# A change to a kernel

A Trainium2 kernel in Tile for eight cores. Each change is traced through the code before it is run; then its result is given, and at the end why.

## The inputs

From the reference program:

~~~python
kernel_name = 'mk_flamingo_gated_d1_seqx_r8_0335cd'
~~~

The reference program's inputs, by name, type and shape, before any split over the cores:

~~~text
x: bfloat16 [4, 256, 256]
ctx_512: bfloat16 [4, 256, 64]
g_xattn: bfloat16 [1]
g_ffn: bfloat16 [1]
L0_xattn_W0: bfloat16 [8, 64, 32]
L0_xattn_a_self0: bfloat16 [8, 32]
L0_xattn_a_neigh0: bfloat16 [8, 32]
L0_xattn_b0: bfloat16 [8, 32]
L0_xattn_W1: bfloat16 [8, 256, 32]
L0_xattn_a_self1: bfloat16 [8, 32]
L0_xattn_a_neigh1: bfloat16 [8, 32]
L0_xattn_b1: bfloat16 [8, 32]
L0_ffn_w_router: bfloat16 [8, 256]
L0_ffn_wg: bfloat16 [8, 640, 256]
L0_ffn_wu: bfloat16 [8, 640, 256]
L0_ffn_wd: bfloat16 [8, 256, 640]
L0_ffn_sg: bfloat16 [2, 640, 256]
L0_ffn_su: bfloat16 [2, 640, 256]
L0_ffn_sd: bfloat16 [2, 256, 640]
~~~

## The kernel

This version passes the check below.

~~~python
import contextlib
import concourse.bass as bass
from concourse import mybir
from concourse.replica_groups import get_cc_xor_peer_info
from concourse.masks import make_identity
BF = mybir.dt.bfloat16
F32 = mybir.dt.float32
A = mybir.AluOpType
AF = mybir.ActivationFunctionType
AX = mybir.AxisListType
ET = mybir.EngineType
ALL8 = [list(range(8))]
BATCH = ("core_a", "core_b")
CHIP = ("core_a", "core_b", "hbm")
EPS = 1e-05
BIG = 1e10
def input_shard_spec():
    return {
        "x": (BATCH, "hbm", None),
        "ctx_512": (BATCH, None, None),
        "L0_ffn_wg": (CHIP, None, None),
        "L0_ffn_wu": (CHIP, None, None),
        "L0_ffn_wd": (CHIP, None, None),
    }
def kernel(tc, ins, outs):
    nc = tc.nc
    P = 128
    ins = {k: v[tuple(slice(None) for _ in v.shape)] for k, v in ins.items()}
    out = outs[0][:, :, :]
    x, ctx = ins["x"], ins["ctx_512"]
    es = contextlib.ExitStack()
    with es:
        sb = es.enter_context(tc.sbuf_pool(name="sb", bufs=1))
        wk = es.enter_context(tc.sbuf_pool(name="wk", bufs=3))
        gat = contextlib.ExitStack()
        ps_w = gat.enter_context(tc.psum_pool(name="ps_w", bufs=1))
        ps_e = gat.enter_context(tc.psum_pool(name="ps_e", bufs=3))
        ps_t = gat.enter_context(tc.psum_pool(name="ps_t", bufs=2))
        ps_o = gat.enter_context(tc.psum_pool(name="ps_o", bufs=2))
        def flat(ap):
            return ap.flatten()
        ctx_n = sb.tile([P, 2, 64], BF, name="ctx_n")
        W0r = sb.tile([64, 256], BF, name="W0r")
        ar0 = sb.tile([4, P], BF, name="ar0")
        ar1 = sb.tile([4, P], BF, name="ar1")
        xs = sb.tile([P, 256], BF, name="xs")
        nc.sync.dma_start(out=ctx_n[:], in_=ctx[0].rearrange("(c p) f -> p c f", p=P))
        nc.scalar.dma_start(out=xs[:], in_=x[0])
        nc.sync.dma_start(out=W0r[:].rearrange("f (h o) -> f h o", h=8), in_=ins["L0_xattn_W0"].rearrange("h f o -> f h o"))
        nc.sync.dma_start(out=ar0[0:2], in_=flat(ins["L0_xattn_a_self0"]).rearrange("(c p) -> c p", p=P))
        nc.sync.dma_start(out=ar0[2:4], in_=flat(ins["L0_xattn_a_neigh0"]).rearrange("(c p) -> c p", p=P))
        warm = sb.tile([1, 1], F32, name="warm")
        nc.vector.memset(warm[:], 0.0)
        nc.scalar.activation(warm[:], warm[:], AF.Exp)
        b0r = sb.tile([1, 256], BF, name="b0r")
        b1r = sb.tile([1, 256], BF, name="b1r")
        nc.sync.dma_start(out=b0r[:], in_=flat(ins["L0_xattn_b0"]).unsqueeze(0))
        pid = nc.sync.partition_id()
        q4 = nc.sync.snap((pid & 3) * P)
        rq = nc.sync.snap((pid & 4) * 160 + (pid & 3) * P)
        rL = nc.sync.snap((pid & 4) * 160 + (pid & 3) * 32 + 512)
        jr = nc.sync.snap((pid & 4) * 64)
        W1r = sb.tile([P, 2, 256], BF, name="W1r")
        for c in range(2):
            nc.sync.dma_start(out=W1r[:, c].rearrange("p (h o) -> p h o", h=8),
                              in_=ins["L0_xattn_W1"][:, c * P:(c + 1) * P, :].rearrange("h p o -> p h o"))
        nc.sync.dma_start(out=ar1[0:2], in_=flat(ins["L0_xattn_a_self1"]).rearrange("(c p) -> c p", p=P))
        nc.sync.dma_start(out=ar1[2:4], in_=flat(ins["L0_xattn_a_neigh1"]).rearrange("(c p) -> c p", p=P))
        gts = sb.tile([P, 2], BF, name="gts")
        nc.sync.dma_start(out=gts[:, 0:1], in_=ins["g_xattn"].unsqueeze(0).to_broadcast([P, 1]))
        nc.sync.dma_start(out=gts[:, 1:2], in_=ins["g_ffn"].unsqueeze(0).to_broadcast([P, 1]))
        nc.sync.dma_start(out=b1r[:], in_=flat(ins["L0_xattn_b1"]).unsqueeze(0))
        sg_n = sb.tile([P, 256], BF, name="sg_n")
        su_n = sb.tile([P, 256], BF, name="su_n")
        sgL_n = sb.tile([32, 256], BF, name="sgL_n")
        suL_n = sb.tile([32, 256], BF, name="suL_n")
        sd_n = sb.tile([P, 2, P], BF, name="sd_n")
        for nat, natL, nm in ((sg_n, sgL_n, "L0_ffn_sg"), (su_n, suL_n, "L0_ffn_su")):
            nc.sync.dma_start(out=nat[:], in_=ins[nm].rearrange("j i h -> (j i) h")[bass.ds(rq, P), :])
            nc.sync.dma_start(out=natL[:], in_=ins[nm].rearrange("j i h -> (j i) h")[bass.ds(rL, 32), :])
        nc.sync.dma_start(out=sd_n[:], in_=ins["L0_ffn_sd"].rearrange("j h i -> (j h) i")[bass.ds(jr, 256), bass.ds(q4, P)].rearrange("(c p) i -> p c i", p=P))
        wg_n = sb.tile([P, 5, 256], BF, name="wg_n")
        wu_n = sb.tile([P, 5, 256], BF, name="wu_n")
        wd_n = sb.tile([P, 2, 640], BF, name="wd_n")
        sdL_n = sb.tile([P, 2, 2, P], BF, name="sdL_n")
        wr_n = sb.tile([8, 256], BF, name="wr_n")
        nc.sync.dma_start(out=wg_n[:], in_=ins["L0_ffn_wg"][0].rearrange("(b p) h -> p b h", p=P))
        nc.sync.dma_start(out=wu_n[:], in_=ins["L0_ffn_wu"][0].rearrange("(b p) h -> p b h", p=P))
        nc.sync.dma_start(out=wd_n[:], in_=ins["L0_ffn_wd"][0].rearrange("(c p) i -> p c i", p=P))
        for j in range(2):
            nc.sync.dma_start(out=sdL_n[:, j], in_=ins["L0_ffn_sd"][j, :, 512:640].rearrange("(c p) i -> p c i", p=P))
        nc.sync.dma_start(out=wr_n[:], in_=ins["L0_ffn_w_router"])
        ident = sb.tile([P, P], BF, name="ident")
        make_identity(nc, ident[:])
        mhalf = sb.tile([P, 1], F32, name="mhalf")
        nc.gpsimd.memset(mhalf[:], -0.5)
        hsel = sb.tile([P, 2, 8], F32, name="hsel")
        nc.gpsimd.memset(hsel[:], 1.0)
        nc.gpsimd.affine_select(out=hsel[:], in_=hsel[:], pattern=[[P, 2], [-32, 8]], compare_op=A.is_ge,
                                fill=0.0, base=0, channel_multiplier=1)
        nc.gpsimd.affine_select(out=hsel[:], in_=hsel[:], pattern=[[-P, 2], [32, 8]], compare_op=A.is_ge,
                                fill=0.0, base=31, channel_multiplier=-1)
        ones_r = sb.tile([1, P], BF, name="ones_r")
        nc.gpsimd.memset(ones_r[:], 1.0)
        ft0 = sb.tile([P, 2, 8, 33], BF, name="ft0")
        nc.gpsimd.memset(ft0[:, :, :, 32:33], 1.0)
        ft1 = sb.tile([P, 2, 8, 33], BF, name="ft1")
        nc.gpsimd.memset(ft1[:, :, :, 32:33], 1.0)
        ppar = nc.gpsimd.snap((nc.gpsimd.partition_id() & 1) * P)
        tpar = nc.tensor.snap((nc.tensor.partition_id() & 1) * P)
        low = sb.tile([P, 8, 8], F32, name="low")
        ebase = sb.tile([P, 8], F32, name="ebase")
        man = tc.manual_schedule(engines={ET.PE, ET.Activation, ET.DVE})
        with man:
            def cols_of(ar, name):
                t = ps_o.tile([P, 4], BF, name=name + "p", tag="o")
                nc.tensor.transpose(t[:], ar[:], ident[0:4, 0:4])
                acol = sb.tile([P, 2, 2, 8], BF, name=name)
                def mul():
                    nc.vector.tensor_tensor(out=acol[:].rearrange("p c t h -> p t c h"),
                                            in0=t[:].rearrange("p (t c) -> p t c", t=2).unsqueeze(3).to_broadcast([P, 2, 2, 8]),
                                            in1=hsel[:].unsqueeze(1).to_broadcast([P, 2, 2, 8]), op=A.mult)
                return acol, mul
            st1 = sb.tile([P, 6], F32, name="st1")
            mv1 = sb.tile([P, 2], F32, name="mv1")
            rstd1 = sb.tile([P, 1], F32, name="rstd1")
            M0 = sb.tile([P, 256], F32, name="M0")
            M1 = sb.tile([P, 256], F32, name="M1")
            ctxT = sb.tile([64, 256], BF, name="ctxT")
            W0T = sb.tile([P, 2, 64], BF, name="W0T")
            ws0 = sb.tile([64, 2, 8], BF, name="ws0")
            pt = ps_t.tile([64, 256], BF, name="pt", tag="pT")
            for c in range(2):
                nc.tensor.transpose(pt[:, c * P:(c + 1) * P], ctx_n[:, c, :], ident[:])
            nc.vector.tensor_copy(ctxT[:], pt[:])
            nc.vector.bn_stats(out=st1[:], in_=xs[:])
            nc.vector.bn_aggr(out=mv1[:], in_=st1[:])
            nc.vector.tensor_scalar(out=rstd1[:], in0=mv1[:, 1:2], scalar1=EPS, scalar2=None, op0=A.add)
            nc.gpsimd.tensor_tensor(out=rstd1[:], in0=rstd1[:], in1=mhalf[:], op=A.pow)
            pw0 = ps_t.tile([P, 2, 64], BF, name="pw0", tag="pT")
            for c in range(2):
                nc.tensor.transpose(pw0[:, c, :], W0r[:, c * P:(c + 1) * P], ident[0:64, 0:64])
            nc.scalar.copy(W0T[:], pw0[:])
            acol0, mul0 = cols_of(ar0, "acol0")
            mul0()
            pws = ps_o.tile([64, 16], F32, name="pws", tag="o")
            for c in range(2):
                nc.tensor.matmul(pws[:], lhsT=W0T[:, c, :], rhs=acol0[:, c].rearrange("p t h -> p (t h)"), start=(c == 0), stop=(c == 1))
            nc.vector.tensor_scalar(out=ws0[:].rearrange("p t h -> p (t h)"), in0=pws[:], scalar1=0.2, scalar2=None, op0=A.mult)
            nc.vector.tensor_scalar(out=M0[:], in0=xs[:], scalar1=mv1[:, 0:1], scalar2=rstd1[:], op0=A.subtract, op1=A.mult)
            nc.vector.tensor_scalar(out=M0[:], in0=M0[:], scalar1=1.0, scalar2=BIG, op0=A.subtract, op1=A.mult)
            def score_psum(p):
                return ps_e.tile([P, 2, 256], F32, name="pe")
            def self_scores(n_ch, own, ws, name):
                t = ps_w.tile([P, 8], F32, name=name + "p", tag="w")
                for c in range(n_ch):
                    nc.tensor.matmul(t[:], lhsT=own(c), rhs=ws(c), start=(c == 0), stop=(c == n_ch - 1))
                s = sb.tile([P, 8], F32, name=name)
                nc.vector.tensor_scalar(out=s[:], in0=t[:], scalar1=4.0, scalar2=None, op0=A.mult)
                return s
            def layer(pes, s4, biased, M, ft, tail, dve_heads, slot, last_scores):
                r, rM, z, nm, al, pT, aT, o = [{} for _ in range(8)]
                def R(h):
                    r[h] = wk.tile([P, 256], F32, name="r", bufs=4)
                    kw = dict(bias=s4[:, h:h + 1]) if h // 2 in biased else {}
                    nc.scalar.activation(r[h][:], pes[h // 2][:, h % 2], AF.Relu, scale=4.0, **kw)
                def m(h):
                    rM[h] = wk.tile([P, 256], F32, name="rM", bufs=4)
                    eng = nc.vector if h in dve_heads else nc.gpsimd
                    eng.tensor_tensor(out=rM[h][:], in0=r[h][:], in1=M[:], op=A.add)
                def T(h):
                    z[h] = wk.tile([P, 256], F32, name="z", bufs=4)
                    nm[h] = wk.tile([P, 1], F32, name="nm", bufs=4)
                    nc.vector.tensor_tensor_reduce(out=z[h][:], in0=pes[h // 2][:, h % 2], in1=rM[h][:], scale=-1.0, scalar=3.0e38,
                                                   op0=A.add, op1=A.min, accum_out=nm[h][:])
                def E(h):
                    al[h] = wk.tile([P, 256], BF, name="al", bufs=4)
                    nc.scalar.activation(al[h][:], z[h][:], AF.Exp, bias=nm[h][:], scale=-1.0)
                def F(h):
                    if h % 2 == 0:
                        pT[h // 2] = ps_t.tile([P, 2, 2, P], BF, name="pT")
                    for mc in range(2):
                        nc.tensor.transpose(pT[h // 2][:, h % 2, mc, :], al[h][:, mc * P:(mc + 1) * P], ident[:])
                def C(p):
                    aT[p] = wk.tile([P, 2, 2, P], BF, name="aT")
                    nc.vector.tensor_copy(aT[p][:], pT[p][:])
                def X(p):
                    if p % 2 == 0:
                        o[p // 2] = ps_o.tile([P, 4, 33], F32, name="o")
                    for j in range(2):
                        h = 2 * p + j
                        for mc in range(2):
                            nc.tensor.matmul(o[p // 2][:, h % 4, :], lhsT=aT[p][:, j, mc, :], rhs=ft[:, mc, h, :],
                                             start=(mc == 0), stop=(mc == 1))
                def part(half):
                    return o[half]
                R(0); R(1); m(0); R(2); T(0); m(1); R(3); m(2); E(0); F(0); T(1); m(3)
                pes.append(last_scores())
                slot(0)
                R(4); E(1); F(1); T(2); m(4); R(5); T(3); m(5); C(0); X(0); E(2); F(2); R(6); m(6); T(4); E(3); F(3)
                R(7); m(7); T(5); C(1); X(1); E(4); F(4); T(6); E(5); F(5)
                slot(1)
                E(6)
                t0 = tail(0, o[0])
                next(t0)
                T(7)
                C(2); X(2); F(6); E(7); F(7)
                slot(2)
                next(t0, None)
                C(3); X(3)
                slot(3)
                for _ in tail(1, o[1]):
                    pass
            def elu_parts(o, bias):
                rd = wk.tile([P, 4], F32, name="rd")
                nc.vector.reciprocal(rd[:], o[:, :, 32])
                v = wk.tile([P, 4, 32], F32, name="v")
                nc.vector.tensor_tensor(out=v[:], in0=o[:, :, 0:32], in1=rd[:].unsqueeze(2).to_broadcast([P, 4, 32]), op=A.mult)
                vf = v[:].rearrange("p h o -> p (h o)")
                ev = wk.tile([P, P], F32, name="ev")
                nc.scalar.activation(ev[:], vf, AF.Exp)
                rv = wk.tile([P, P], F32, name="rv")
                nc.vector.tensor_scalar(out=rv[:], in0=vf, scalar1=0.0, scalar2=bias, op0=A.max, op1=A.subtract)
                return ev, rv
            def feats(lhs, n_ch, rhs, brow, ft, m, copy):
                pf = ps_w.tile([P, 8, 32], F32, name="pf", tag="w")
                for c in range(n_ch):
                    nc.tensor.matmul(pf[:], lhsT=lhs(c, m), rhs=rhs(c), start=(c == 0), stop=False)
                nc.tensor.matmul(pf[:], lhsT=ones_r[:], rhs=brow[:], start=False, stop=True)
                copy(ft[:, m, :, 0:32], pf[:])
            dcopy = nc.vector.tensor_copy
            acopy = nc.scalar.copy
            def scores0(p):
                pe = score_psum(p)
                nc.tensor.matmul(pe[:], lhsT=ctxT[:, bass.ds(tpar, P)],
                                 rhs=ws0[:, 0, 2 * p:2 * p + 2].unsqueeze(2).to_broadcast([64, 2, 256]), start=True, stop=False)
                for j in range(2):
                    h = 2 * p + j
                    nc.tensor.matmul(pe[:, j, :], lhsT=ws0[:, 1, h:h + 1].to_broadcast([64, P]),
                                     rhs=ctxT[:], start=False, stop=(j == 1))
                return pe
            f0 = lambda m: feats(lambda c, m: ctxT[:, m * P:(m + 1) * P], 1, lambda c: W0r[:], b0r, ft0, m, acopy)
            pes0 = [scores0(0)]
            f0(0)
            pes0.append(scores0(1))
            f0(1)
            pes0.append(scores0(2))
            nc.gpsimd.tensor_copy(M1[:, 0:P], M0[:, bass.ds(ppar, P)])
            nc.gpsimd.tensor_copy(M1[:, P:256], M0[:, bass.ds(nc.gpsimd.snap(P - ppar), P)])
            h_n = sb.tile([P, 2, P], BF, name="h_n")
            hT = sb.tile([P, 2, P], BF, name="hT")
            hTp = sb.tile([P, 2, P], BF, name="hTp")
            shT = sb.tile([P, 2, 2, 160], BF, name="shT")
            sdT = sb.tile([P, 256], BF, name="sdT")
            ws1 = sb.tile([P, 2, 2, 8], BF, name="ws1")
            W1T = sb.tile([P, 2, 256], BF, name="W1T")
            tg = sb.tile([P, 2], F32, name="tg")
            xmt = sb.tile([P, 256], F32, name="xmt")
            def tail0(half, o):
                ev, rv = elu_parts(o, 1.0)
                yield
                nc.vector.scalar_tensor_tensor(out=h_n[:, half], in0=ev[:], scalar=1.0, in1=rv[:], op0=A.min, op1=A.add)
                hp = ps_t.tile([P, P], BF, name="hp", tag="pT")
                nc.tensor.transpose(hp[:], h_n[:, half], ident[:])
                nc.vector.tensor_copy(hT[:, half], hp[:])
            pend = []
            def slot0(i):
                if i == 0:
                    t = ps_w.tile([P, 2, 256], BF, name="tw1", tag="w")
                    for d in range(2):
                        for c in range(2):
                            nc.tensor.transpose(t[:, d, c * P:(c + 1) * P], W1r[:, c, d * P:(d + 1) * P], ident[:])
                    pend.append(t)
                elif i == 1:
                    nc.vector.tensor_copy(W1T[:], pend.pop()[:])
                elif i == 2:
                    acol1, mul1 = cols_of(ar1, "acol1")
                    mul1()
                    t = ps_w.tile([P, 2, 16], F32, name="tws1", tag="w")
                    for c in range(2):
                        for d in range(2):
                            nc.tensor.matmul(t[:, c, :], lhsT=W1T[:, d, c * P:(c + 1) * P], rhs=acol1[:, d].rearrange("p t h -> p (t h)"),
                                             start=(d == 0), stop=(d == 1))
                    nc.vector.tensor_scalar(out=ws1[:].rearrange("p c t h -> p c (t h)"), in0=t[:], scalar1=0.2, scalar2=None, op0=A.mult)
                else:
                    ts = ps_w.tile([P, 2, 2, 160], BF, name="ts", tag="w")
                    for i, (nat, natL) in enumerate(((sg_n, sgL_n), (su_n, suL_n))):
                        for k in range(2):
                            nc.tensor.transpose(ts[:, i, k, 0:P], nat[:, k * P:(k + 1) * P], ident[:])
                            nc.tensor.transpose(ts[:, i, k, P:160], natL[:, k * P:(k + 1) * P], ident[0:32, 0:32])
                    pend.append(ts)
            layer(pes0, None, (), M0, ft0, tail0, (0, 1), slot0, lambda: scores0(3))
            with tc.collective(replica_groups=ALL8, shared_outs=[hTp[:]], sems=1, stream="pair", alternate_barrier_sems=True) as cc:
                for arm in tc.SwitchCoreId([ET.Pool], n=128):
                    peer = get_cc_xor_peer_info(arm.logical, 1)
                    cc.remote_dma(hTp[:], hT[:], remote_sem=cc.sems[0], pid=peer.peer_pid,
                                  routing_id=peer.peer_routing_id, dma_engine_mask=peer.peer_dma_mask)
                cc.wait_inc(cc.sems[0], 16, acquire=[hTp[:]])
            def nb(i):
                return (hT, hTp)[i]
            def scores1(pe, p, side):
                for j in range(2):
                    h = 2 * p + j
                    for c in range(2):
                        nc.tensor.matmul(pe[:, j, side * P:(side + 1) * P], lhsT=ws1[:, c, 1, h:h + 1].to_broadcast([P, P]),
                                         rhs=nb(side)[:, c, :], start=(c == 0), stop=(c == 1))
            nc.scalar.copy(shT[:], pend.pop()[:])
            pes1 = [score_psum(p) for p in range(3)]
            s41 = self_scores(2, lambda c: hT[:, c, :], lambda c: ws1[:, c, 0], "s41")
            for p in range(3):
                scores1(pes1[p], p, 0)
            f1 = lambda m, copy: feats(lambda c, m: nb(m)[:, c, :], 2, lambda c: W1r[:, c], b1r, ft1, m, copy)
            f1(0, acopy)
            td = ps_t.tile([P, 256], BF, name="td", tag="pT")
            for c in range(2):
                nc.tensor.transpose(td[:, c * P:(c + 1) * P], sd_n[:, c, :], ident[:])
            nc.scalar.activation(tg[:], gts[:], AF.Tanh)
            nc.scalar.copy(sdT[:], td[:])
            for p in range(3):
                scores1(pes1[p], p, 1)
            nc.gpsimd.tensor_scalar(out=xmt[:], in0=xs[:], scalar1=tg[:, 0:1], scalar2=None, op0=A.subtract)
            shA = sb.tile([P, 8, 640], BF, name="shA")
            shB = sb.tile([P, 8, 256], BF, name="shB")
            x1 = sb.tile([P, 256], F32, name="x1")
            st2 = sb.tile([P, 2, 6], F32, name="st2")
            wgT = sb.tile([P, 2, 640], BF, name="wgT")
            wuT = sb.tile([P, 2, 640], BF, name="wuT")
            wdT = sb.tile([P, 5, 256], BF, name="wdT")
            sdLT = sb.tile([P, 2, 256], BF, name="sdLT")
            def turn_gu(nat, T, k):
                t = ps_w.tile([P, 640], BF, name="tw", tag="w")
                for b in range(5):
                    nc.tensor.transpose(t[:, b * P:(b + 1) * P], nat[:, b, k * P:(k + 1) * P], ident[:])
                return lambda copy: copy(T[:, k, :], t[:])
            def turn_d(c):
                t = ps_w.tile([P, 5, P], BF, name="tv", tag="w")
                for b in range(5):
                    nc.tensor.transpose(t[:, b, :], wd_n[:, c, b * P:(b + 1) * P], ident[:])
                return lambda copy: copy(wdT[:, :, c * P:(c + 1) * P], t[:])
            def turn_dl():
                t = ps_w.tile([P, 2, 256], BF, name="tl", tag="w")
                for j in range(2):
                    for c in range(2):
                        nc.tensor.transpose(t[:, j, c * P:(c + 1) * P], sdL_n[:, j, c, :], ident[:])
                return lambda copy: copy(sdLT[:], t[:])
            def slot1(i):
                if i == 0:
                    f1(1, dcopy)
                    pend.append(turn_gu(wg_n, wgT, 0))
                elif i == 1:
                    pend.pop()(dcopy)
                    pend.append(turn_gu(wg_n, wgT, 1))
                elif i == 2:
                    pend.pop()(dcopy)
                    pend.append(turn_gu(wu_n, wuT, 0))
                else:
                    pend.pop()(acopy)
            def tail1(half, o):
                hs = slice(half * P, (half + 1) * P)
                ev, rv = elu_parts(o, 0.0)
                yield
                s1 = wk.tile([P, P], F32, name="s1")
                nc.vector.scalar_tensor_tensor(out=s1[:], in0=ev[:], scalar=1.0, in1=rv[:], op0=A.min, op1=A.add)
                nc.vector.scalar_tensor_tensor(out=x1[:, hs], in0=s1[:], scalar=tg[:, 0:1], in1=xmt[:, hs], op0=A.mult, op1=A.add)
                nc.vector.bn_stats(out=st2[:, half], in_=x1[:, hs])
            def last1():
                pe = score_psum(3)
                for side in range(2):
                    scores1(pe, 3, side)
                return pe
            for dst, src in ((shA, shT[:].rearrange("p a k i -> p (a k i)")), (shB, sdT[:])):
                with tc.collective(replica_groups=ALL8, shared_outs=[dst[:]], sems=1, stream="w" + dst.name) as cc:
                    inc = cc.remote_dma_broadcast_einops(dst[:], src, remote_sem=cc.sems[0], repeat="R p f -> S p R f")
                    cc.wait_inc(cc.sems[0], inc, acquire=[dst[:]])
            layer(pes1, s41, (0, 1, 2, 3), M1, ft1, tail1, (0,), slot1, last1)
            nc.gpsimd.memset(low[:], 1.0)
            nc.gpsimd.affine_select(out=low[:], in_=low[:], pattern=[[1, 8], [-1, 8]], compare_op=A.is_gt,
                                    fill=0.0, base=0, channel_multiplier=0)
            nc.gpsimd.memset(ebase[:], 2.718281828459045)
            shL = sb.tile([P, 2, 4, 4, 32], BF, name="shL")
            for j in range(2):
                nc.gpsimd.tensor_copy(shL[:, j].rearrange("p q r i -> p r q i"),
                                      shA[:, 4 * j:4 * j + 4, :].rearrange("p r (q i) -> p r q i", q=4)[:, :, :, P:160])
            mv2 = sb.tile([P, 2], F32, name="mv2")
            rstd2 = sb.tile([P, 1], F32, name="rstd2")
            nc.vector.bn_aggr(out=mv2[:], in_=st2[:])
            nc.vector.tensor_scalar(out=rstd2[:], in0=mv2[:, 1:2], scalar1=EPS, scalar2=None, op0=A.add)
            nc.gpsimd.tensor_tensor(out=rstd2[:], in0=rstd2[:], in1=mhalf[:], op=A.pow)
            nc.scalar.activation(warm[:], warm[:], AF.Silu)
            turn_gu(wu_n, wuT, 1)(acopy)
            turn_d(0)(acopy)
            xh = sb.tile([P, 256], BF, name="xh")
            nc.vector.tensor_scalar(out=xh[:], in0=x1[:], scalar1=mv2[:, 0:1], scalar2=rstd2[:], op0=A.subtract, op1=A.mult)
            px = ps_t.tile([P, 2, P], BF, name="px", tag="pT")
            for c in range(2):
                nc.tensor.transpose(px[:, c, :], xh[:, c * P:(c + 1) * P], ident[:])
            x2T = sb.tile([P, 2, P], BF, name="x2T")
            nc.vector.tensor_copy(x2T[:], px[:])
            xf = sb.tile([P, 256], F32, name="xf")
            nc.vector.tensor_scalar(out=xf[:], in0=x1[:], scalar1=mv2[:, 0:1], scalar2=rstd2[:], op0=A.subtract, op1=A.mult)
            xl = sb.tile([P, 256], BF, name="xl")
            nc.vector.tensor_tensor(out=xl[:], in0=xf[:], in1=xh[:], op=A.subtract)
            pxl = ps_t.tile([P, 2, P], BF, name="pxl", tag="pT")
            for c in range(2):
                nc.tensor.transpose(pxl[:, c, :], xl[:, c * P:(c + 1) * P], ident[:])
            x2L = sb.tile([P, 2, P], BF, name="x2L")
            nc.vector.tensor_copy(x2L[:], pxl[:])
            pw = ps_o.tile([P, 2, 8], BF, name="pw", tag="o")
            for c in range(2):
                nc.tensor.transpose(pw[:, c, :], wr_n[:, c * P:(c + 1) * P], ident[0:8, 0:8])
            wrT = sb.tile([P, 2, 8], BF, name="wrT")
            nc.vector.tensor_copy(wrT[:], pw[:])
            pl = ps_o.tile([P, 8], F32, name="pl", tag="o")
            for i, t in enumerate([x2T, x2L]):
                for c in range(2):
                    nc.tensor.matmul(pl[:], lhsT=t[:, c, :], rhs=wrT[:, c, :], start=(i == 0 and c == 0), stop=(i == 1 and c == 1))
            nl = sb.tile([P, 8], F32, name="nl")
            nc.vector.tensor_scalar(out=nl[:], in0=pl[:], scalar1=-1.0, scalar2=None, op0=A.mult)
            turn_d(1)(acopy)
            turn_dl()(acopy)
        xg = sb.tile([P, 8, 2, P], BF, name="xg")
        with tc.collective(replica_groups=ALL8, shared_outs=[xg[:]], sems=1) as cc:
            inc = cc.remote_dma_broadcast_einops(xg[:], x2T[:], remote_sem=cc.sems[0], repeat="R p k t -> S p R k t")
            cc.wait_inc(cc.sems[0], inc, acquire=[xg[:]])
        gat.close()
        sc = sb.tile([P, 8], F32, name="sc")
        nc.gpsimd.tensor_tensor(out=sc[:], in0=ebase[:], in1=nl[:], op=A.pow)
        nc.vector.tensor_scalar(out=sc[:], in0=sc[:], scalar1=1.0, scalar2=None, op0=A.add)
        nc.vector.reciprocal(sc[:], sc[:])
        mine = sc[:].unsqueeze(2).to_broadcast([P, 8, 8])
        them = sc[:].unsqueeze(1).to_broadcast([P, 8, 8])
        eq = sb.tile([P, 8, 8], F32, name="eq")
        gt = sb.tile([P, 8, 8], F32, name="gt")
        nc.vector.tensor_tensor(out=eq[:], in0=them, in1=mine, op=A.is_equal)
        nc.vector.tensor_tensor(out=gt[:], in0=them, in1=mine, op=A.is_gt)
        nc.vector.tensor_tensor(out=eq[:], in0=eq[:], in1=low[:], op=A.mult)
        nc.vector.tensor_tensor(out=gt[:], in0=gt[:], in1=eq[:], op=A.add)
        rank = sb.tile([P, 8], F32, name="rank")
        nc.vector.tensor_reduce(out=rank[:], in_=gt[:], axis=AX.X, op=A.add)
        cw = sb.tile([P, 8], F32, name="cw")
        nc.vector.scalar_tensor_tensor(out=cw[:], in0=rank[:], scalar=1.5, in1=sc[:], op0=A.is_lt, op1=A.mult)
        csum = sb.tile([P, 1], F32, name="csum")
        nc.vector.tensor_reduce(out=csum[:], in_=cw[:], axis=AX.X, op=A.add)
        nc.vector.reciprocal(csum[:], csum[:])
        comb = sb.tile([P, 8], F32, name="comb")
        nc.vector.tensor_scalar(out=comb[:], in0=cw[:], scalar1=csum[:], scalar2=None, op0=A.mult)
        diag = sb.tile([P, 8, P], BF, name="diag")
        nc.gpsimd.tensor_tensor(out=diag[:], in0=ident[:].unsqueeze(1).to_broadcast([P, 8, P]),
                                in1=comb[:].unsqueeze(2).to_broadcast([P, 8, P]), op=A.mult)
        ps_g = es.enter_context(tc.psum_pool(name="ps_g", bufs=1))
        ps_y = es.enter_context(tc.psum_pool(name="ps_y", bufs=1))
        py = ps_y.tile([P, 256], F32, name="py", tag="y10")
        prev = None
        n_done = 0
        def sdown(blocks, act, first, last):
            for i, b in enumerate(blocks):
                rhs = shB[:, b, :] if b < 8 else sdLT[:, b - 8, :]
                nc.tensor.matmul(py[:], lhsT=act[:, i * P:(i + 1) * P], rhs=rhs,
                                 start=(first and i == 0), stop=(last and i == len(blocks) - 1))
        for blocks in ((0, 1, 2, 3), (4, 5, 6, 7), (8, 9)):
            n = len(blocks) * P
            pg = ps_g.tile([P, 512], F32, name="pg", tag="pg%d" % (n_done % 2))
            pu = ps_g.tile([P, 512], F32, name="pu", tag="pu%d" % (n_done % 2))
            n_done += 1
            for a, dst in ((0, pg), (1, pu)):
                for i, b in enumerate(blocks):
                    for k in range(2):
                        o0 = (a * 2 + k) * 160
                        if b < 8:
                            lhs = shA[:, b, o0:o0 + P]
                        else:
                            lhs = shL[:, b - 8, a * 2 + k].rearrange("p r i -> p (r i)")
                        nc.tensor.matmul(dst[:, i * P:(i + 1) * P], lhsT=lhs, rhs=x2T[:, k, :], start=(k == 0), stop=(k == 1))
            sg = wk.tile([P, 512], BF, name="sg")
            nc.scalar.activation(sg[:, 0:n], pg[:, 0:n], AF.Silu)
            act = wk.tile([P, 512], BF, name="acts")
            nc.vector.tensor_tensor(out=act[:, 0:n], in0=pu[:, 0:n], in1=sg[:, 0:n], op=A.mult)
            if prev is not None:
                sdown(*prev, first=(prev[0][0] == 0), last=False)
            prev = (blocks, act)
        sdown(*prev, first=False, last=True)
        xsh = sb.tile([P, 256], F32, name="xsh")
        nc.vector.scalar_tensor_tensor(out=xsh[:], in0=py[:], scalar=tg[:, 1:2], in1=x1[:], op0=A.mult, op1=A.add)
        acts = sb.tile([P, 2, 5, 512], BF, name="acts_all")
        po = [[ps_y.tile([P, 4, P], F32, name="po%d%d" % (f, h), tag="y%d%d" % (f, h)) for h in range(2)] for f in range(2)]
        def down(f, hf, b):
            for t in range(4):
                nc.tensor.matmul(po[f][hf][:, t, :], lhsT=acts[:, hf, b, t * P:(t + 1) * P],
                                 rhs=wdT[:, b, f * P:(f + 1) * P], start=(b == 0 and t == 0), stop=(b == 4 and t == 3))
        prev = None
        for hf in range(2):
            for b in range(5):
                pg = ps_g.tile([P, 512], F32, name="pg", tag="pg%d" % (n_done % 2))
                pu = ps_g.tile([P, 512], F32, name="pu", tag="pu%d" % (n_done % 2))
                n_done += 1
                for dst, T in ((pg, wgT), (pu, wuT)):
                    for k in range(2):
                        nc.tensor.matmul(dst[:], lhsT=T[:, k, b * P:(b + 1) * P], rhs=xg[:, 4 * hf:4 * hf + 4, k, :],
                                         start=(k == 0), stop=(k == 1))
                sg = wk.tile([P, 512], BF, name="sg")
                nc.scalar.activation(sg[:], pg[:], AF.Silu)
                nc.vector.tensor_tensor(out=acts[:, hf, b, :], in0=pu[:], in1=sg[:], op=A.mult)
                if prev is not None:
                    down(0, *prev)
                prev = (hf, b)
        down(0, *prev)
        yr = [[sb.tile([P, 8, P], BF, name="yr%d" % f) for f in range(2)]][0]
        fall = [sb.tile([P, 8, P], BF, name="fall%d" % f) for f in range(2)]
        ysend = [sb.tile([P, 8, P], BF, name="ysend%d" % f) for f in range(2)]
        def send(f):
            ea = nc.scalar.copy(ysend[f][:, 0:4], po[f][0][:])
            eb = nc.vector.tensor_copy(ysend[f][:, 4:8], po[f][1][:])
            with tc.collective(replica_groups=ALL8, shared_outs=[yr[f][:]], sems=1, stream="y%d" % f) as cc:
                inc = cc.remote_dma_broadcast_einops(yr[f][:], ysend[f][:], remote_sem=cc.sems[0], rearrange="R p (S) f -> S p (R) f")
                cc.wait_inc(cc.sems[0], inc, acquire=[yr[f][:]])
        def finish(f):
            ys = ps_g.tile([P, P], F32, name="ys", tag="pg%d" % f)
            for e in range(8):
                nc.tensor.matmul(ys[:], lhsT=diag[:, e, :], rhs=yr[f][:, e, :], start=(e == 0), stop=(e == 7))
            fin = wk.tile([P, P], BF, name="fin")
            nc.vector.scalar_tensor_tensor(out=fin[:], in0=ys[:], scalar=tg[:, 1:2], in1=xsh[:, f * P:(f + 1) * P], op0=A.mult, op1=A.add)
            with tc.collective(replica_groups=ALL8, shared_outs=[fall[f][:]], sems=1, stream="f%d" % f) as cc:
                inc = cc.remote_dma_broadcast_einops(fall[f][:], fin[:], remote_sem=cc.sems[0], repeat="R p f -> S p R f")
                cc.wait_inc(cc.sems[0], inc, acquire=[fall[f][:]])
            nc.sync.dma_start(out=out.rearrange("b (n p) f -> p (b n) f", p=P)[:, :, f * P:(f + 1) * P], in_=fall[f][:])
        send(0)
        for hf in range(2):
            for b in range(5):
                down(1, hf, b)
        send(1)
        finish(0)
        finish(1)
~~~

## The check

Each version is built for the chip and then run in the instruction-level simulator with its race detector on. The run must end, and the outputs must be finite and agree with the reference within bounds. A version can fail by a data race, a semaphore race, a deadlock, NaN or inf, wrong values, a read of memory that it has not written, or a refusal by the build. The simulator fills memory that was never written with NaN and refuses most reads of bytes that still belong to an earlier tile. Tile gives a tile its slot at its first write; tiles of one tag take their slots in the order in which the code first writes them, while other ready work may be reordered; a deadlock over slots is found when the kernel is built.

## Change 1, to the kernel above

~~~diff
--- before.py
+++ after.py
@@ -91,7 +91,10 @@
             nc.sync.dma_start(out=sdL_n[:, j], in_=ins["L0_ffn_sd"][j, :, 512:640].rearrange("(c p) i -> p c i", p=P))
         nc.sync.dma_start(out=wr_n[:], in_=ins["L0_ffn_w_router"])
         ident = sb.tile([P, P], BF, name="ident")
-        make_identity(nc, ident[:])
+        with tc.high_priority():
+            make_identity(nc, ident[:])
+        junk = sb.tile([P, 512], BF, name="junk")
+        nc.vector.memset(junk[:], 0.0)
         mhalf = sb.tile([P, 1], F32, name="mhalf")
         nc.gpsimd.memset(mhalf[:], -0.5)
         hsel = sb.tile([P, 2, 8], F32, name="hsel")
@@ -107,11 +110,15 @@
         ft1 = sb.tile([P, 2, 8, 33], BF, name="ft1")
         nc.gpsimd.memset(ft1[:, :, :, 32:33], 1.0)
         ppar = nc.gpsimd.snap((nc.gpsimd.partition_id() & 1) * P)
-        tpar = nc.tensor.snap((nc.tensor.partition_id() & 1) * P)
         low = sb.tile([P, 8, 8], F32, name="low")
         ebase = sb.tile([P, 8], F32, name="ebase")
         man = tc.manual_schedule(engines={ET.PE, ET.Activation, ET.DVE})
         with man:
+            tpar = nc.tensor.snap((nc.tensor.partition_id() & 1) * P)
+            warm_ps = ps_w.tile([P, 512], F32, name="warm_ps", tag="w")
+            def spin(n, cols=512):
+                for _ in range(n):
+                    nc.tensor.matmul(warm_ps[:, 0:cols], lhsT=junk[:, 0:P], rhs=junk[:, 0:cols], start=True, stop=True)
             def cols_of(ar, name):
                 t = ps_o.tile([P, 4], BF, name=name + "p", tag="o")
                 nc.tensor.transpose(t[:], ar[:], ident[0:4, 0:4])
@@ -121,6 +128,14 @@
                                             in0=t[:].rearrange("p (t c) -> p t c", t=2).unsqueeze(3).to_broadcast([P, 2, 2, 8]),
                                             in1=hsel[:].unsqueeze(1).to_broadcast([P, 2, 2, 8]), op=A.mult)
                 return acol, mul
+            def feats(lhs, n_ch, rhs, brow, ft, m, copy, pool=None, tag=None):
+                pf = (pool or ps_w).tile([P, 8, 32], F32, name="pf", tag="w" if pool is None else tag)
+                for c in range(n_ch):
+                    nc.tensor.matmul(pf[:], lhsT=lhs(c, m), rhs=rhs(c), start=(c == 0), stop=False)
+                nc.tensor.matmul(pf[:], lhsT=ones_r[:], rhs=brow[:], start=False, stop=True)
+                copy(ft[:, m, :, 0:32], pf[:])
+            dcopy = nc.vector.tensor_copy
+            acopy = nc.scalar.copy
             st1 = sb.tile([P, 6], F32, name="st1")
             mv1 = sb.tile([P, 2], F32, name="mv1")
             rstd1 = sb.tile([P, 1], F32, name="rstd1")
@@ -129,6 +144,7 @@
             ctxT = sb.tile([64, 256], BF, name="ctxT")
             W0T = sb.tile([P, 2, 64], BF, name="W0T")
             ws0 = sb.tile([64, 2, 8], BF, name="ws0")
+            spin(4)
             pt = ps_t.tile([64, 256], BF, name="pt", tag="pT")
             for c in range(2):
                 nc.tensor.transpose(pt[:, c * P:(c + 1) * P], ctx_n[:, c, :], ident[:])
@@ -137,12 +153,17 @@
             nc.vector.bn_aggr(out=mv1[:], in_=st1[:])
             nc.vector.tensor_scalar(out=rstd1[:], in0=mv1[:, 1:2], scalar1=EPS, scalar2=None, op0=A.add)
             nc.gpsimd.tensor_tensor(out=rstd1[:], in0=rstd1[:], in1=mhalf[:], op=A.pow)
+            spin(1, 256)
             pw0 = ps_t.tile([P, 2, 64], BF, name="pw0", tag="pT")
             for c in range(2):
                 nc.tensor.transpose(pw0[:, c, :], W0r[:, c * P:(c + 1) * P], ident[0:64, 0:64])
             nc.scalar.copy(W0T[:], pw0[:])
+            spin(1, 256)
             acol0, mul0 = cols_of(ar0, "acol0")
             mul0()
+            f0 = lambda m: feats(lambda c, m: ctxT[:, m * P:(m + 1) * P], 1, lambda c: W0r[:], b0r, ft0, m, acopy, ps_e, "pe")
+            f0(0)
+            f0(1)
             pws = ps_o.tile([64, 16], F32, name="pws", tag="o")
             for c in range(2):
                 nc.tensor.matmul(pws[:], lhsT=W0T[:, c, :], rhs=acol0[:, c].rearrange("p t h -> p (t h)"), start=(c == 0), stop=(c == 1))
@@ -158,7 +179,7 @@
                 s = sb.tile([P, 8], F32, name=name)
                 nc.vector.tensor_scalar(out=s[:], in0=t[:], scalar1=4.0, scalar2=None, op0=A.mult)
                 return s
-            def layer(pes, s4, biased, M, ft, tail, dve_heads, slot, last_scores):
+            def layer(pes, s4, biased, M, ft, tail, dve_heads, slot, last_scores, late):
                 r, rM, z, nm, al, pT, aT, o = [{} for _ in range(8)]
                 def R(h):
                     r[h] = wk.tile([P, 256], F32, name="r", bufs=4)
@@ -167,7 +188,7 @@
                 def m(h):
                     rM[h] = wk.tile([P, 256], F32, name="rM", bufs=4)
                     eng = nc.vector if h in dve_heads else nc.gpsimd
-                    eng.tensor_tensor(out=rM[h][:], in0=r[h][:], in1=M[:], op=A.add)
+                    return eng.tensor_tensor(out=rM[h][:], in0=r[h][:], in1=M[:], op=A.add)
                 def T(h):
                     z[h] = wk.tile([P, 256], F32, name="z", bufs=4)
                     nm[h] = wk.tile([P, 1], F32, name="nm", bufs=4)
@@ -194,10 +215,11 @@
                                              start=(mc == 0), stop=(mc == 1))
                 def part(half):
                     return o[half]
-                R(0); R(1); m(0); R(2); T(0); m(1); R(3); m(2); E(0); F(0); T(1); m(3)
+                R(0); R(1); m(0); R(2); T(0); m(1); R(3); mi = m(2); late(mi.ins); E(0); F(0); T(1); m(3)
                 pes.append(last_scores())
+                R(4); E(1); F(1); T(2); m(4); R(5); T(3); m(5); C(0); X(0); E(2); F(2)
                 slot(0)
-                R(4); E(1); F(1); T(2); m(4); R(5); T(3); m(5); C(0); X(0); E(2); F(2); R(6); m(6); T(4); E(3); F(3)
+                R(6); m(6); T(4); E(3); F(3)
                 R(7); m(7); T(5); C(1); X(1); E(4); F(4); T(6); E(5); F(5)
                 slot(1)
                 E(6)
@@ -222,14 +244,6 @@
                 rv = wk.tile([P, P], F32, name="rv")
                 nc.vector.tensor_scalar(out=rv[:], in0=vf, scalar1=0.0, scalar2=bias, op0=A.max, op1=A.subtract)
                 return ev, rv
-            def feats(lhs, n_ch, rhs, brow, ft, m, copy):
-                pf = ps_w.tile([P, 8, 32], F32, name="pf", tag="w")
-                for c in range(n_ch):
-                    nc.tensor.matmul(pf[:], lhsT=lhs(c, m), rhs=rhs(c), start=(c == 0), stop=False)
-                nc.tensor.matmul(pf[:], lhsT=ones_r[:], rhs=brow[:], start=False, stop=True)
-                copy(ft[:, m, :, 0:32], pf[:])
-            dcopy = nc.vector.tensor_copy
-            acopy = nc.scalar.copy
             def scores0(p):
                 pe = score_psum(p)
                 nc.tensor.matmul(pe[:], lhsT=ctxT[:, bass.ds(tpar, P)],
@@ -239,12 +253,7 @@
                     nc.tensor.matmul(pe[:, j, :], lhsT=ws0[:, 1, h:h + 1].to_broadcast([64, P]),
                                      rhs=ctxT[:], start=False, stop=(j == 1))
                 return pe
-            f0 = lambda m: feats(lambda c, m: ctxT[:, m * P:(m + 1) * P], 1, lambda c: W0r[:], b0r, ft0, m, acopy)
-            pes0 = [scores0(0)]
-            f0(0)
-            pes0.append(scores0(1))
-            f0(1)
-            pes0.append(scores0(2))
+            pes0 = [scores0(0), scores0(1), scores0(2)]
             nc.gpsimd.tensor_copy(M1[:, 0:P], M0[:, bass.ds(ppar, P)])
             nc.gpsimd.tensor_copy(M1[:, P:256], M0[:, bass.ds(nc.gpsimd.snap(P - ppar), P)])
             h_n = sb.tile([P, 2, P], BF, name="h_n")
@@ -289,7 +298,7 @@
                             nc.tensor.transpose(ts[:, i, k, 0:P], nat[:, k * P:(k + 1) * P], ident[:])
                             nc.tensor.transpose(ts[:, i, k, P:160], natL[:, k * P:(k + 1) * P], ident[0:32, 0:32])
                     pend.append(ts)
-            layer(pes0, None, (), M0, ft0, tail0, (0, 1), slot0, lambda: scores0(3))
+            layer(pes0, None, (), M0, ft0, tail0, (0, 1), slot0, lambda: scores0(3), lambda i: None)
             with tc.collective(replica_groups=ALL8, shared_outs=[hTp[:]], sems=1, stream="pair", alternate_barrier_sems=True) as cc:
                 for arm in tc.SwitchCoreId([ET.Pool], n=128):
                     peer = get_cc_xor_peer_info(arm.logical, 1)
@@ -368,11 +377,13 @@
                 for side in range(2):
                     scores1(pe, 3, side)
                 return pe
-            for dst, src in ((shA, shT[:].rearrange("p a k i -> p (a k i)")), (shB, sdT[:])):
-                with tc.collective(replica_groups=ALL8, shared_outs=[dst[:]], sems=1, stream="w" + dst.name) as cc:
-                    inc = cc.remote_dma_broadcast_einops(dst[:], src, remote_sem=cc.sems[0], repeat="R p f -> S p R f")
-                    cc.wait_inc(cc.sems[0], inc, acquire=[dst[:]])
-            layer(pes1, s41, (0, 1, 2, 3), M1, ft1, tail1, (0,), slot1, last1)
+            def send_shared(after):
+                with tc.issue_after(after):
+                    for dst, src in ((shA, shT[:].rearrange("p a k i -> p (a k i)")), (shB, sdT[:])):
+                        with tc.collective(replica_groups=ALL8, shared_outs=[dst[:]], sems=1, stream="w" + dst.name) as cc:
+                            inc = cc.remote_dma_broadcast_einops(dst[:], src, remote_sem=cc.sems[0], repeat="R p f -> S p R f")
+                            cc.wait_inc(cc.sems[0], inc, acquire=[dst[:]])
+            layer(pes1, s41, (0, 1, 2, 3), M1, ft1, tail1, (0,), slot1, last1, send_shared)
             nc.gpsimd.memset(low[:], 1.0)
             nc.gpsimd.affine_select(out=low[:], in_=low[:], pattern=[[1, 8], [-1, 8]], compare_op=A.is_gt,
                                     fill=0.0, base=0, channel_multiplier=0)
~~~

### Trace

1. The hunks, in order.
   - `make_identity` is wrapped in `tc.high_priority()`. A new `junk` [128,512] BF takes 1 KiB per partition and is zeroed on DVE.
   - `tpar` moves inside `with man:`. `warm_ps` (`ps_w`, tag "w", [128,512] F32) and `spin` are new.
   - `feats`, `dcopy` and `acopy` move up, and `feats` gains `pool` and `tag`.
   - Three groups of `spin` calls are added (4, 1, 1).
   - `f0` moves before `pws` and uses `ps_e`, tag "pe".
   - `layer` gains `late`, `m` returns its instruction, and `late(mi.ins)` follows `m(2)`.
   - `slot(0)` moves from before `R(4)` to after `F(2)`.
   - `pes0` becomes three consecutive score calls.
   - The `shA`/`shB` collectives move into `send_shared`, under `tc.issue_after`.

2. Identity and junk. Does every new operand have a writer? `nc.vector.memset(junk[:], 0.0)` covers all 512 columns. `spin` reads `junk[:, 0:P]` and `junk[:, 0:cols]` with cols 512 or 256, all written earlier. Both are bf16 in SBUF and the output is 512 fp32, which is 2048 bytes: one bank, as the Trainium skill's PSUM page allows for one matmul. The 1 KiB growth is small.

3. PSUM banks. The pools hold 1 + 3 + 2 + 2 = 8 banks, all of them. Does tag "pe" open a second family of slots? `score_psum` passes `name="pe"` without a tag. The same convention appears in `ps_t.tile(..., name="pT")` beside `tag="pT"`; were those different families, the passing kernel would already need more than 8 banks. So "pe" is the same family and the total stays 8.

4. Tag "w", one slot. `warm_ps` has its last access at the third `spin` call, before `cols_of(ar0, ...)`. It has no reader, so its release depends only on PE writes. The next "w" tile is `tw1` in `slot0(0)`, later in PE order. No wait runs backward.

5. Tag "pe", three slots. The order of first writes is pf(0), pf(1), pes0[0], pes0[1], pes0[2], pes0[3].
   - The first three take free slots. pes0[1] and pes0[2] need the two `acopy` reads, which stand before them in ACT order and depend only on the pf matmuls.
   - pes0[3] needs pes0[0] released, whose last readers are `R(1)` and `T(1)`, both before `pes.append(last_scores())`.
   - `T(1)` needs `m(1)`, on DVE for layer 0 with `(0, 1)`.
   - No cycle appears.

6. Inputs of the moved `f0`. `ctxT` is written by the DVE copy after `pt`, which precedes it. `W0r`, `b0r` and `ones_r` are written above. `ft0[:, m, :, 0:32]` is written for m = 0 and 1 before layer 0, and column 32 by memset. `X(0)` in layer 0 reads `ft0[:, 0:2, h, :]`, fully written.

7. `tpar`. It is still defined before `scores0` uses it, now in PE's ordered stream. The first read comes later in that stream, so nothing is undefined.

8. Moved `slot(0)` in layer 0. `slot0(0)` only transposes `W1r` into `tw1` and pushes it. `slot0(1)` pops it after `F(5)`, `slot0(2)` runs after `F(7)`, and `slot0(3)` pushes `ts` after `X(3)`. Each "w" tile is consumed before the next one except `ts`, whose copy follows layer 0 and precedes `s41p`. Nothing between old and new position reads `W1T` or `ws1`, so layer 0 closes.

9. Moved `slot(0)` in layer 1. `slot1(0)` does more: `f1(1, dcopy)` and then `turn_gu(wg_n, wgT, 0)`. The first is the only writer of `ft1[:, 1, :, 0:32]`; before the layer only `f1(0, acopy)` runs, writing `ft1[:, 0, :, 0:32]`. Who reads the second half first?
   - The changed line is `R(4); E(1); F(1); T(2); m(4); R(5); T(3); m(5); C(0); X(0); E(2); F(2)`, followed by `slot(0)`.
   - `X(0)` runs four matmuls: (h=0, mc=0), (h=0, mc=1), (h=1, mc=0), (h=1, mc=1), with `rhs=ft[:, mc, h, :]`.
   - The second reads `ft1[:, 1, 0, 0:33]` and the fourth `ft1[:, 1, 1, 0:33]`. Of those 33 columns only column 32 has been written, by the Pool memset. Columns 0 to 31 have no writer yet.

10. Can a dependency or reordering still put the copy first? PE and DVE are in `manual_schedule`, so the pf matmuls of `f1(1)` follow `X(0)` on PE, and the copy needs those matmuls. In traced order the read precedes the write, so the recorded dependency makes the copy wait for the read. The read happens first on every schedule and on every core. Before the change, `slot(0)` stood ahead of `R(4)` and therefore ahead of `X(0)`.

11. What do those bytes hold? `ft1` comes from `sb` with bufs=1 and has its own address for the whole kernel, so no earlier tile owned it. The simulator fills never-written SBUF with NaN. The second matmul of `X(0)` accumulates NaN into `o[0][:, 0, 0:32]`, and the fourth into head 1. From there the damage would pass through `elu_parts`, `s1`, `x1[:, 0:128]`, `st2`, `mv2` and all of `xh`.

12. A middle and the last trip. `X(1)` follows `slot(0)` and reads `ft1[:, 1, 2:4, :]` after the copy, which is correct. `X(2)` and `X(3)` are correct too. The damage is limited to heads 0 and 1 at the source, but `bn_aggr` over the row spreads it to all 256 columns.

13. `late` and the collectives. In layer 1, `dve_heads` is `(0,)`, so `m(2)` is a Pool instruction and `mi.ins` is a valid anchor for Pool work. `shT` and `sdT` are copied before the layer, and `shA`/`shB` are read only after it. `cc.wait_inc` may hold `m(3)` on Pool, but all eight cores send at that point and the sources need nothing from `m(3)`. Each collective keeps its own stream and semaphore. The internals of the priority and issue-after calls are not shown; no printed line makes a cycle.

14. Ranking. The only fault found is the early `X(0)` in layer 1, certain on every schedule. The build sees a tile that is partly written, so no printed rule refuses it there. The underlying cause is an unwritten read (close to G), but unwritten SBUF is filled with NaN rather than refused, so it should appear as NaN in the PSUM accumulation. The forecast is failure by NaN.

Verdict before the run: it produces NaN or inf (chance of passing: 4 in 100).

### Result

The version read memory that it had not written, or went out of bounds.

~~~text
concourse.bass_interp.WorkerFailure: Worker process crashed during simulation: 1 (exit code 1), 2 (exit code 1), 3 (exit code 1), 4 (exit code 1), 5 (exit code 1), 6 (exit code 1), 7 (exit code 1), 8 (exit code 1)
Worker 1 raised RuntimeError: Attempt to read data for sbuf tensor ft1_177 (id: 32) accessed memory that's partially uninitialized
(The other workers' errors are in this exception's `raised`, and on stderr.)
~~~

## Trying a fix

Step 9 found this fault: `ft1_177` is `ft1`, whose columns 0 to 31 of half 1 are still unwritten when layer 1's `X(0)` reads them. `f1(1, dcopy)` must precede `X(0)`; ending `last1` with it restores that order and leaves the moved `slot(0)` in place.

~~~diff
--- before.py
+++ after.py
@@ -355,5 +355,4 @@
             def slot1(i):
                 if i == 0:
-                    f1(1, dcopy)
                     pend.append(turn_gu(wg_n, wgT, 0))
                 elif i == 1:
@@ -377,4 +376,5 @@
                 for side in range(2):
                     scores1(pe, 3, side)
+                f1(1, dcopy)
                 return pe
             def send_shared(after):
~~~

`last1` runs before `R(4)`, so all of `ft1` is written before `X(0)`. On tag "w" the order stays `s41p`, both `pf` tiles, then `tw`, and each is copied out before the next. The copy needs `hTp`, which the scores just before it need too. What remains is a fault the early stop hid, most likely in the `shA` and `shB` collectives under `tc.issue_after`; no printed line shows one. Chance of passing: 88 in 100.

The patched version passed the check.

The run confirms that `last1` fills the second half of `ft1` in time, and that the collectives in `send_shared` show no further fault in the simulator; the patched version was not run on a chip. The patch cures the fault. It gives up the later place of `f1(1, dcopy)` only; `turn_gu` keeps its new one. By the code's order, directly before the `layer(pes1, ...)` call would serve too (not run). No run tested the other hunks alone.

## Why change 1 failed

The deciding rule is that a matmul's read of bytes without an earlier writer is refused; it comes from the message, and the order comes from the code. In the first kernel `slot(0)` stood before `R(4)`, which kept the copy of `f1(1, dcopy)` ahead of `X(0)`.

A chip would be harmed too (not run): by the code's order `X(0)` would use whatever bytes SBUF held there, likely giving wrong sums for heads 0 and 1.

The trace in hindsight. The trace found the fault, but not the kind of failure: the read itself was refused, and no NaN was reported. Step 9 decided it.

Step 14 is false where it says "unwritten SBUF is filled with NaN rather than refused"; the message shows a refused read. The run also stopped before the NaN that step 11 follows into `o[0]` could be seen.

Step 13 is false in "`cc.wait_inc` may hold `m(3)` on Pool"; by default it executes nothing and holds no engine, and this core's later reads and writes of `shA` and `shB` wait.

Step 10 holds: it had ruled out a reordering that puts the copy first. Step 13 left the priority and issue-after internals open; the patched version, which keeps both, passed in the simulator.

To carry over. When a shared callback inside a layer routine is moved, check for each layer what its callback writes and whether any instruction between the old and new place reads it; here one callback was harmless and the other held the only writer of columns 0 to 31 of half of `ft1`.
